# A change to a kernel

A Trainium2 kernel in raw Bass. Each change is traced through the code before it is run; then its result is given, and at the end why.

## The inputs

From the reference program:

~~~python
kernel_name = 'mk_xattn_seq_d2_seqx_r8_dc13a5'
~~~

The reference program's inputs, by name, type and shape:

~~~text
x: float32 [32, 56, 128]
ctx_1024: float32 [32, 1500, 128]
mask_BxS_bf0: bool [32, 56]
L0_xattn_sa_wqkv: float32 [128, 384]
L0_xattn_sa_wproj: float32 [128, 128]
L0_xattn_sa_bproj: float32 [128]
L0_xattn_ed_wkv: float32 [128, 256]
L0_xattn_ed_wq: float32 [128, 128]
L0_xattn_ed_wproj: float32 [128, 128]
L0_xattn_ed_bproj: float32 [128]
L0_xattn_ff_w1: float32 [128, 512]
L0_xattn_ff_b1: float32 [512]
L0_xattn_ff_w2: float32 [512, 128]
L0_xattn_ff_b2: float32 [128]
L0_xattn_ln1_g: float32 [128]
L0_xattn_ln1_b: float32 [128]
L0_xattn_ln2_g: float32 [128]
L0_xattn_ln2_b: float32 [128]
L0_xattn_ln3_g: float32 [128]
L0_xattn_ln3_b: float32 [128]
L1_xattn_attn_norm_w: float32 [128]
L1_xattn_to_qkv_w: float32 [128, 3072]
L1_xattn_to_out_w: float32 [1024, 128]
L1_xattn_persist_mem: float32 [16, 16, 64]
L1_xattn_mem_pool_norm_w: float32 [128]
L1_xattn_to_mem_tokens_w: float32 [128, 128]
L1_xattn_ff_norm_w: float32 [128]
L1_xattn_ff_w1: float32 [128, 682]
L1_xattn_ff_b1: float32 [682]
L1_xattn_ff_w2: float32 [341, 128]
L1_xattn_ff_b2: float32 [128]
~~~

## The kernel

This version passes the check below. Parts that the changes do not touch are left out, as marked.

~~~python
from contextlib import ExitStack
import numpy as np
import concourse.bass as bass
from concourse import mybir
F32 = mybir.dt.float32
F16 = mybir.dt.float16
BF16 = mybir.dt.bfloat16
I32 = mybir.dt.int32
ALU = mybir.AluOpType
ACT = mybir.ActivationFunctionType
AX = mybir.AxisListType
B, T, C = 32, 56, 128
J = 1500
H0, D0 = 16, 8
H1, D1 = 16, 64
NPAIR = B // 2
TP = 64
# ... lines 18 to 21 left out
U = 4
DFF, DFFP = 341, 384
PREFIX, NM = 32, 16
NK1 = T + 1 + PREFIX - NM
EPS0, EPS1 = 1e-5, 1.1920929e-07
def constants():
    p = np.arange(128)
    ident = np.eye(128, dtype=np.float32)
# ... lines 30 to 36 left out
    causal1 = np.zeros((128, NK1), np.float32)
# ... lines 38 to 48 left out
def program(nc, dram):
    ctx = ExitStack()
    with ctx:
        def sb(name, shape, dt=F32):
            return ctx.enter_context(nc.sbuf_tensor(name + "_sb", shape, dt))
        def sem(name):
            return ctx.enter_context(nc.semaphore(name))
        ps_a = ctx.enter_context(nc.psum_tensor("ps_a", [128, 1024], F32))
        ps_b = ctx.enter_context(nc.psum_tensor("ps_b", [128, 1024], F32))
        ps_c = ctx.enter_context(nc.psum_tensor("ps_c", [128, 1024], F32))
        ps_d = ctx.enter_context(nc.psum_tensor("ps_d", [128, 1024], F32))
        banks = [(ps_a, ps_b, ps_c, ps_d)[n // 2][:, 512 * (n % 2):512 * (n % 2) + 512] for n in range(8)]
        const = sb("const", [128, CONST_WIDTH])
        at = 0
        ident = const[:, at:at + 128]; at += 128
# ... lines 64 to 67 left out
        causal1 = const[:, at:at + NK1]; at += NK1
# ... lines 69 to 72 left out
        x_all = sb("x_all", [128, NPAIR, C])
        on_all = sb("on_all", [128, B, TP])
        pool_all = sb("pool_all", [128, B])
        NJ = H1 // 2
        w_qk1 = sb("w_qk1", [128, 2, 1024])
        w_v1 = sb("w_v1", [128, 1024])
        w_out1 = sb("w_out1", [128, NJ, C])
        w_mem = sb("w_mem", [128, C])
        w_up1 = sb("w_up1", [128, 6, 128])
        w_down1 = sb("w_down1", [128, 3, C])
        cols1 = sb("cols1", [128, 3 + 6])
        row_b1 = sb("row_b1", [128, C])
        persist_k = sb("persist_k", [128, NJ, NM])
        loaded1 = sem("loaded1")
        n_loads1 = 16 * 9
        early = ExitStack()
        def sbe(name, shape, dt=F32):
            return early.enter_context(nc.sbuf_tensor(name + "_sb", shape, dt))
# ... lines 91 to 96 left out
        rstd = sbe("rstd", [128, NPAIR])
# ... lines 98 to 106 left out
        def sbm(name, shape, dt=F32):
            return self_only.enter_context(nc.sbuf_tensor(name + "_sb", shape, dt))
# ... lines 109 to 115 left out
        context_in = [sem(f"cross_context_in{r}") for r in range(3)]
        def load_context(sp, b, r):
            sp.dma_start(context[r][:], dram["ctx"][b].rearrange("(p k) c -> p k c", k=KT)).then_inc(context_in[r], 16)
        loaded = sem("loaded")
        steps_counted = sem("steps_counted")
# ... lines 121 to 129 left out
        def rsqrt(ve, link, y, v, tmp, eps):
            link(nc.vector.tensor_scalar(v, v, eps, None, ALU.add))
            rsqrt_guess(link, y, v)
            for _ in range(3):
                rsqrt_step(link, y, v, tmp)
        def chain(eng, semaphore, base, per):
            count = [0]
            def link(ins):
                count[0] += 1
                ins.then_inc(semaphore, 1)
                eng.wait_ge(semaphore, base + count[0])
# ... lines 141 to 144 left out
        x_clear, x_loaded = sem("x_clear"), sem("x_loaded")
# ... lines 146 to 151 left out
        Q = {n: context_in if n == "context_in" else [sem(f"cross_{n}{r}") for r in range(3)] if n.endswith("_in") else sem("cross_" + n) for n in per}
        ln_chain, sum_chain, cleared = sem("ln_chain"), sem("sum_chain"), sem("cleared")
        NLN = 9
        A = {n: sem("rows_" + n) for n in ("z_ready", "zt_done", "xn3_ready", "xn1_ready", "z2_ready", "z2t_done",
                                           "xq_ready", "q2_done", "q_high", "q_high_out", "q_low", "q_low_out", "scales_ready")}
        ln_rows = sem("ln_rows")
        NLINKS_SELF = 17 + 2 + 2 + 11
        queries_in = [sem(f"cross_queries_in{r}") for r in range(2)]
        def context_sums(pool, b, r):
            link, ends = chain(pool, sum_chain, b * 3, 3)
            rows = context[r]
# ... lines 163 to 168 left out
        def context_normed(r, first=0, end=KT):
# ... lines 170 to 175 left out
        def context_deviation(pool, b):
            link, ends = chain(pool, ln_chain, b * NLN, NLN)
            mu, var, tmp, rstd = ln[:, 0, :], ln[:, 1, :], ln[:, 3, :], ln[:, 4, :]
# ... lines 179 to 187 left out
            nc.gpsimd.tensor_tensor(ln[:, 5, :], mu, rstd, ALU.mult).then_inc(Q["stats_ready"], 1)
            ends()
        with self_only, ExitStack() as p1:
            def sb1(name, shape, dt=F32):
                return p1.enter_context(nc.sbuf_tensor(name + "_sb", shape, dt))
# ... lines 193 to 206 left out
            NIT = NPAIR // U
# ... lines 208 to 211 left out
            S = {n: sem("self_" + n) for n in names}
            dve1 = sem("dve1")
# ... lines 214 to 218 left out
            with nc.Block() as block:
# ... lines 220 to 253 left out
                def _(pe):
# ... lines 255 to 272 left out
                    pe.wait_ge(A["xn1_ready"], NIT)
# ... lines 274 to 280 left out
                    def scores0(i, u):
# ... lines 282 to 290 left out
                        for b2 in range(2):
                            for half in range(2):
                                rows = slice(64 * half, 64 * half + 64)
# ... lines 294 to 362 left out
                def _(act):
# ... lines 364 to 368 left out
                    def keys_out(i):
                        act.wait_ge(S["k_done"], i + 1)
                        nc.scalar.copy(k0[:], banks[5]).then_inc(S["k0_ready"], 1)
                    def queries_out(i):
                        act.wait_ge(S["q_done"], i + 1)
                        nc.scalar.mul(q0[:], banks[4], float(C) ** -0.5).then_inc(S["q0_ready"], 1)
                    for i in range(NIT):
# ... lines 376 to 385 left out
                        for step in range(U + 2):
# ... lines 387 to 393 left out
                            for part in range(2) if u >= 0 else []:
# ... lines 395 to 397 left out
                                nc.scalar.copy(e0_t[u % 2][:, 4 * part:4 * part + 4, :],
                                               banks[3 + 4 * part].rearrange("p (c t) -> p c t", c=4)).then_inc(S["et_ready"], 1)
# ... lines 400 to 402 left out
                        nc.scalar.copy(o0_t[:], banks[1]).then_inc(S["o0t_ready"], 1)
# ... lines 404 to 406 left out
                def _(pool):
                    nc.gpsimd.memset(x_all[:], 0.0).then_inc(x_clear, 1)
# ... lines 409 to 445 left out
                def _(ve):
# ... lines 447 to 463 left out
                    for q in range(NIT):
                        ve.wait_ge(A["xn3_ready"], q + 1)
                        nc.vector.tensor_scalar(xn[:, q, 0, :], banks[q], cols[:, 0:1], cols[:, 1:2], ALU.mult,
                                                ALU.add).then_inc(A["xn1_ready"], 1)
# ... lines 468 to 481 left out
                    def rows_counted(first, end):
                        for n in range(first, end):
                            ins = nc.vector.bn_stats(stats[:, n, :], r1[:, n, :])
                        row_link(ins)
                        for n in range(first, end):
                            ins = nc.vector.bn_aggr(meanvar[:, n, :], stats[:, n, :])
                        row_link(ins)
                    for i in range(NIT):
# ... lines 490 to 511 left out
                        for u in range(U):
# ... lines 513 to 516 left out
                            if u == 1:
                                wait("v_done")
                                nc.vector.tensor_tensor(v_wide[:].rearrange("p n c h d -> p (n c) h d"),
                                                        ps_d[:, :].rearrange("p (n h d) -> p n h d", h=2, d=D0),
                                                        own_half.unsqueeze(1).unsqueeze(3).broadcast_to([128, 16 * U, 2, D0]),
                                                        ALU.mult).then_inc(S["v_ready"], 1)
# ... lines 523 to 540 left out
                        nc.vector.tensor_tensor(o0[:].rearrange("p (n d) -> p n d", d=D0),
                                                banks[0].rearrange("p (n d) -> p n d", d=D0),
                                                s_sum[:].rearrange("p u h -> p (u h)").unsqueeze(2).broadcast_to([128, U * H0, D0]),
                                                ALU.mult).then_inc(S["o0_ready"], 1)
# ... lines 545 to 547 left out
        with ExitStack() as p2:
            def sb2(name, shape, dt=F32):
                return p2.enter_context(nc.sbuf_tensor(name + "_sb", shape, dt))
# ... lines 551 to 577 left out
            keys_filled = [sem(f"keys_filled{r}") for r in range(3)]
            NG = NPAIR // U
            first_queries = sem("first_queries")
# ... lines 581 to 588 left out
            o_chain = sem("o_chain")
            m_chain = sem("m_chain")
# ... lines 591 to 623 left out
            with nc.Block() as block:
# ... lines 625 to 655 left out
                def _(sp):
                    def fill_keys(r):
                        sp.dma_start(keys[r][3:128:PARTS, :, 0:J], dram["ones"]).then_inc(keys_filled[r], 16)
# ... lines 659 to 706 left out
                def _(pe):
# ... lines 708 to 726 left out
                    def emit(b, r, has):
# ... lines 728 to 739 left out
                        def rows_turn(q):
                            pe.wait_ge(A["z2_ready"], q + 1)
                            if q > 0:
                                pe.wait_ge(A["q_low"], q)
                            for u in range(U):
                                last = nc.tensor.transpose(ps_d[:, 128 * u:128 * u + 128], z2[:, U * q + u, :], ident)
                            last.then_inc(A["z2t_done"], 1)
# ... lines 747 to 767 left out
                        for s in range(KT):
# ... lines 769 to 832 left out
                            if has(-1) and s == O_BACK:
                                wait("o_rows_ready", -1, 1)
                                alone(pe)
                                nc.tensor.transpose(misc[:, 0:T], o_rows[:], ident[0:T, 0:T]).then_inc(Q["o_rows_t_done"], 1)
                            if has(1) and s == NEG:
# ... lines 838 to 842 left out
                                nc.tensor.transpose(misc[0:8, 0:2 * T], neg_max[:], ident[0:2 * T, 0:2 * T]).then_inc(Q["neg_t_done"], 1)
# ... lines 844 to 852 left out
                def _(act):
# ... lines 854 to 857 left out
                    def rows_turned(q):
                        act.wait_ge(A["z2t_done"], q + 1)
                        nc.scalar.activation(xq[:, q, :], ps_d[:, 0:512], ACT.Identity, bias=cols[:, 3:4],
                                             scale=cols[:, 2:3]).then_inc(A["xq_ready"], 1)
                    def rows_normed(q):
                        for n in range(U * q, U * q + U):
                            ins = nc.scalar.activation(z2[:, n, :], r1[:, n, :], ACT.Identity, bias=newton[:, n:n + 1],
                                                       scale=rstd[:, n:n + 1])
                        ins.then_inc(A["z2_ready"], 1)
# ... lines 867 to 872 left out
                    def queries_high(q):
                        act.wait_ge(A["q2_done"], q + 1)
                        nc.scalar.mul(q_half(q, 0), ps_d[:, 0:512], float(C) ** -0.5).then_inc(A["q_high"], 1)
# ... lines 876 to 880 left out
                    def emit(b, r, has):
# ... lines 882 to 887 left out
                        for s in range(KT):
# ... lines 889 to 898 left out
                            if s > 0 and has(0):
                                wait("scores_done", 0, s + 1)
                                wait("pv_done", 0, s - 1)
                                nc.scalar.activation(probs[s % 2][:].rearrange("p (e n) -> p e n", e=2),
                                                     halves(ps_a[:, :]), ACT.Exp).then_inc(Q["probs_ready"], 1)
# ... lines 904 to 906 left out
                            if has(4) and s == SUM:
                                wait("pool_done", 4, 1)
                                nc.scalar.copy(pool_all[:, b + 4:b + 5], misc[:, 0:1]).then_inc(Q["pooled"], 1)
                            if s == 0 and has(0):
                                wait("scores_done", 0, s + 1)
                                wait("pv_done", 0, s - 1)
                                nc.scalar.activation(probs[s % 2][:].rearrange("p (e n) -> p e n", e=2),
                                                     halves(ps_a[:, :]), ACT.Exp).then_inc(Q["probs_ready"], 1)
# ... lines 915 to 930 left out
                def _(ve):
                    nc.vector.memset(xs_t[:, J:JP], 0.0).then_inc(cleared, 1)
                    row_link, _ = chain(ve, ln_rows, NLINKS_SELF, 0)
                    def rows_normed(q):
                        for n in range(U * q, U * q + U):
                            ins = nc.vector.tensor_scalar(z2[:, n, :], r1[:, n, :], meanvar[:, n, 0:1], rstd[:, n:n + 1],
                                                          ALU.subtract, ALU.mult)
                        ins.then_inc(A["z2_ready"], 1)
                    def queries_low(q):
                        ve.wait_ge(A["q_high"], q + 1)
                        nc.vector.scalar_tensor_tensor(q_half(q, 1), ps_d[:, 0:512], float(C) ** -0.5, q_half(q, 0),
                                                       ALU.mult, ALU.subtract).then_inc(A["q_low"], 1)
# ... lines 943 to 953 left out
                    def clear(first, end):
                        for r in range(first, end):
# ... lines 956 to 959 left out
                            nc.vector.memset(keys[r][:, :, J:JP], 0.0).then_inc(cleared, 1)
                    def emit(b, r, has):
# ... lines 962 to 969 left out
                        for s in range(KT):
# ... lines 971 to 982 left out
                            if has(-1) and s == O_ROWS:
# ... lines 984 to 987 left out
                                rows = o_rows[:].rearrange("p (e q h d) -> p e q h d", e=2, q=4, h=2)
# ... lines 989 to 1016 left out
        with ExitStack() as p3:
            def sb3(name, shape, dt=F32):
                return p3.enter_context(nc.sbuf_tensor(name + "_sb", shape, dt))
            NB = 2 * U
            NIT = NPAIR // U
            NKM = T + 1
            SC = 4 * NK1
            half_gate_b = sb3("half_gate_b", [128, 3])
            ident16 = sb3("ident16", [128, 128], BF16)
            causal16 = sb3("causal16", [128, 4, NK1], BF16)
            mem_rows = sb3("mem_rows", [B, C])
            mem_cols = sb3("mem_cols", [128, B])
            mem_t = sb3("mem_t", [128, B])
            mem_k = sb3("mem_k", [128, NJ, B])
            st_all = sb3("st_all", [128, NPAIR + 1, 6])
            mv_all = sb3("mv_all", [128, NPAIR + 1, 2])
            ms_all = sb3("ms_all", [128, 3, NPAIR + 1])
            xm = sb3("xm", [128, B, TP])
            half_one = sb3("half_one", [128, 1])
            st1 = sb3("st1", [128, U, 6])
            mv1 = sb3("mv1", [128, U, 2])
            ms1 = sb3("ms1", [128, 3, U])
            h = sb3("h", [128, U, C])
            normed = sb3("normed", [128, U, C])
            NTURN = 4
# ... lines 1042 to 1051 stand in the diff
            o1_t = [sb3(f"o1_t{n}", [128, NJ, 128]) for n in range(U)]
            h_t = sb3("h_t", [128, U * 128])
            gate_e = sb3("gate_e", [128, 3, U * 128])
            y = sb3("y", [128, U, C])
            per3 = dict(turn_done=16, turn_read=16, sines=16, rotated=16, v_done=NB, v_ready=NB, s_done=2 * U,
# ... lines 1057 to 1059 left out
            names = ["h_ready", "hn_ready", "ht_done", "ht_ready", "down_done", "y_ready", *per3]
            R = {n: sem("segment_" + n) for n in names}
            stored = sem("stored")
            loaded_v = sem("loaded_v")
            persist_ready = sem("persist_ready")
# ... lines 1065 to 1070 stand in the diff
            WEIGHTED = {2: ((0, 0),), 3: ((0, 1),), 5: ((1, 0),), 6: ((1, 1),), 8: ((2, 0),), 9: ((2, 1),), 11: ((3, 0), (3, 1))}
# ... lines 1072 to 1077 stand in the diff
                    if not isinstance(value, int) or value > 0:
                        eng.wait_ge(R[n], value)
                return wait
            def up_banks(i, m):
                return (banks[2 * m], banks[2 * m + 1]) if i == NIT - 1 else (banks[6], banks[7])
            def slice_of(n):
                return n // 4 % 2, n % 4 + 4 * (n // 8)
            def scores1(u):
                return (ps_a, ps_b)[u % 2][:, :].rearrange("p (r n) -> p r n", r=2)[:, :, 0:SC].rearrange(
                    "p r (j k) -> p r j k", j=4)
            def s1_view(u, half):
                return s1[u][:, 8 * half:8 * half + 8, :].rearrange("p (r j) k -> p r j k", r=2)
            def top1(u, half):
                return s1_max[:, u, 8 * half:8 * half + 8].rearrange("p (r j) -> p r j", r=2)
            with nc.Block() as block:
                @block.sync
                def _(sp):
                    for b2 in range(NB):
                        sp.dma_start(v1[NKM:NK1, b2, :], dram["persist_v"]).then_inc(loaded_v, 16)
                    sp.wait_ge(loaded_v, 16 * NB)
                    sp.sem_inc(stored, 1)
                    for i in range(NIT):
# ... lines 1100 to 1102 left out
                                         y[64 * b2:64 * b2 + T, :, :]).then_inc(stored, 16)
                    sp.wait_ge(stored, 32 * NIT + 1)
                @block.gpsimd
                def _(pool):
# ... lines 1107 to 1113 stand in the diff
                        for n in range(16):
                            wait("turn_read", n + 1)
                            kind, j = slice_of(n)
                            dst = k1[:, j, :, 0:T] if kind else q1[:, j, :].rearrange("p (b t) -> p b t", t=TP)[:, :, 0:T]
                            a, b = turn_a[n % NTURN], turn_b[n % NTURN]
                            nc.gpsimd.tensor_tensor(b[:], b[:], sin[:, 0:T].unsqueeze(1).broadcast_to([128, NB, T]), ALU.mult
                                                    ).then_inc(R["sines"], 1)
                            wait("sines", n + 1)
                            nc.gpsimd.tensor_tensor(dst, a[:], b[:], ALU.add).then_inc(R["rotated"], 1)
                    def softmax(i):
                        wait = waiter3(pool, i)
                        def normalise(u):
                            wait("sum_ready", u + 1)
                            nc.gpsimd.tensor_tensor(s1[u][:], s1[u][:],
                                                    s1_sum[:, u, :].unsqueeze(2).broadcast_to([128, 16, NK1]),
                                                    ALU.mult).then_inc(R["e_normal"], 1)
                        for u in range(U):
# ... lines 1131 to 1134 left out
                            nc.gpsimd.tensor_tensor(s1_view(u, 1), s1_view(u, 1),
                                                    top1(u, 1).unsqueeze(3).broadcast_to([128, 2, 4, NK1]),
# ... lines 1137 to 1139 left out
                    rotate(0)
                    for i in range(NIT):
                        softmax(i)
                        if i + 1 < NIT:
# ... lines 1144 to 1150 stand in the diff
                            last = nc.tensor.matmul(banks[4 + q][:, 128 * u:128 * u + 128],
# ... lines 1152 to 1181 stand in the diff
                    def values1(i, u, half):
                        wait = waiter3(pe, i)
                        if u > 0:
                            wait("v_ready", 2 * u + half - 1)
                        else:
                            wait("o_ready", 2 * U, -1)
                        rows = xm[:, NB * i + 2 * u:NB * i + 2 * u + 2, :].rearrange("p b t -> p (b t)")
                        nc.tensor.matmul(banks[4 + half], rows, w_v1[:, 512 * half:512 * half + 512], start=True, stop=True
                                         ).then_inc(R["v_done"], 1)
# ... lines 1191 to 1261 left out
                    def mlp_up(i, m):
# ... lines 1263 to 1265 left out
                        elif i < NIT - 1:
# ... lines 1267 to 1271 left out
                    def mlp_down(i):
                        wait = waiter3(pe, i)
                        wait("up_ready", 3)
                        for u in range(U):
                            for m in range(3):
                                last = nc.tensor.matmul(banks[6][:, 128 * u:128 * u + 128], gate_e[:, m, 128 * u:128 * u + 128],
                                                        w_down1[:, m, :], start=(m == 0), stop=(m == 2))
                        last.then_inc(R["down_done"], 1)
                    def mlp(i, n):
                        if n == HT_AT:
                            mlp_turned(i)
                        if n in UP_AT:
# ... lines 1284 to 1293 stand in the diff
                        wait = waiter3(pe, i)
                        for half in range(2):
                            wait("rotated", 8 + 8 * half)
                            for u in range(U):
                                scores(i, half, u)
                                if i > 0 and half == 0:
                                    values1(i, u // 2, u % 2)
                        for n in range(16):
                            for u in OUT.get(n, ()) if i > 0 else ():
                                out(i - 1, u)
                            if i + 1 < NIT:
                                projected(i + 1, n)
                            late = LATE_VALUES.get(n, ()) if i > 0 else ()
                            for u, half in late[:1]:
                                values1(i, u, half)
                            for u, part in TURNED.get(n, ()):
                                turned(i, u, part)
                            for u, half in late[1:]:
                                values1(i, u, half)
                            for u, half in WEIGHTED.get(n, ()):
                                weighted(i, u, half)
                            if i > 0:
                                mlp(i - 1, n + EARLIER * (i == NIT - 1))
                    for u in range(U):
                        out(NIT - 1, u)
                    for n in range(16):
                        mlp(NIT - 1, n)
# ... lines 1321 to 1333 stand in the diff
                        for b2 in range(2):
                            ins = nc.scalar.copy(v1[0:NKM, 2 * u + b2, 512 * half:512 * half + 512],
                                                 banks[4 + half][64 * b2:64 * b2 + NKM, :])
                        ins.then_inc(R["v_ready"], 1)
                    def exp1(i, u):
# ... lines 1339 to 1341 left out
                        nc.scalar.activation(s1[u][:], s1[u][:], ACT.Exp, scale=float(D1) ** -0.5).then_inc(R["e_ready"], 1)
                    def turned(i, u, part):
# ... lines 1344 to 1347 left out
                        nc.scalar.copy(e1_t[u % 2][:, 4 * part:4 * part + 4, :],
                                       banks[2 + part % 2][0:NK1, :].rearrange("p (n t) -> p n t", n=4)).then_inc(R["et_ready"], 1)
                    def weighted(i, u, half):
# ... lines 1351 to 1353 left out
                        nc.scalar.copy(o1_t[u][:, 4 * half:4 * half + 4, :],
                                       banks[4 + half].rearrange("p (n t) -> p n t", n=4)).then_inc(R["o_ready"], 1)
                    def mlp(i, n):
                        wait = waiter3(act, i)
                        if n == HT_AT:
                            wait("ht_done")
                            nc.scalar.activation(h_t[:], banks[6], ACT.Identity, scale=cols1[:, 2:3]).then_inc(R["ht_ready"], 1)
                        if n in UP_AT:
                            m = UP_AT.index(n)
                            wait("up_done", m + 1)
                            nc.scalar.activation(gate_e[:, m, :], up_banks(i, m)[1], ACT.Tanh,
                                                 bias=half_gate_b[:, m:m + 1], scale=0.5).then_inc(R["gate_tanh"], 1)
# ... lines 1366 to 1373 stand in the diff
                            values1(i, u // 2, u % 2)
                        for u in range(U + 1):
                            if u < U:
                                wait("s_top", u + 1)
# ... lines 1378 to 1380 left out
                        for n in range(16):
                            late = LATE_VALUES.get(n, ()) if i > 0 else ()
                            for u, half in late[:1]:
                                values1(i, u, half)
                            for u, part in TURNED.get(n, ()):
                                turned(i, u, part)
                            for u, half in late[1:]:
                                values1(i, u, half)
                            for u, half in WEIGHTED.get(n, ()):
                                weighted(i, u, half)
                            if i > 0:
                                mlp(i - 1, n + EARLIER * (i == NIT - 1))
                    for n in range(16):
                        mlp(NIT - 1, n)
# ... lines 1395 to 1440 stand in the diff
                        wait = waiter3(ve, i)
                        link = tail[i][0]
                        ms, rstd, tmp = ms1[:, 0, :], ms1[:, 1, :], ms1[:, 2, :]
                        if n == NORM_AT[0]:
                            wait("out_done", U)
                            nc.vector.tensor_tensor(h[:], banks[7].rearrange("p (u c) -> p u c", u=U),
                                                    x_all[:, U * i:U * i + U, :], ALU.add).then_inc(R["h_ready"], 1)
                            wait("h_ready")
                            for u in range(U):
                                ins = nc.vector.bn_stats(st1[:, u, :], h[:, u, :])
                            link(ins)
                        if n == NORM_AT[1]:
                            for u in range(U):
                                ins = nc.vector.bn_aggr(mv1[:, u, :], st1[:, u, :])
                            link(ins)
                            link(nc.vector.tensor_tensor(ms, mv1[:, :, 0], mv1[:, :, 0], ALU.mult))
                            link(nc.vector.tensor_tensor(ms, ms, mv1[:, :, 1], ALU.add))
                        if n == NORM_AT[2]:
                            rsqrt(ve, link, rstd, ms, tmp, EPS1)
                        if n == NORM_AT[3]:
                            for u in range(U):
                                ins = nc.vector.tensor_scalar(normed[:, u, :], h[:, u, :], ms1[:, 1, u:u + 1], None, ALU.mult)
                            ins.then_inc(R["hn_ready"], 1)
                    def mlp(i, n):
                        wait = waiter3(ve, i)
                        link, ends = tail[i]
                        if n - 1 in UP_AT:
# ... lines 1468 to 1472 left out
                            nc.vector.scalar_tensor_tensor(g, up, cols1[:, 3 + m:4 + m], g, ALU.add,
                                                           ALU.mult).then_inc(R["up_ready"], 1)
# ... lines 1475 to 1484 left out
                    def memory_keys(i):
                        main[i][0](nc.vector.tensor_copy(k1[:, :, :, T:NKM], mem_k[:, :, NB * i:NB * i + NB].unsqueeze(3)))
# ... lines 1487 to 1496 left out
                    def softmax(i):
                        wait = waiter3(ve, i)
                        link, ends = main[i]
                        def total(u):
                            wait("e_ready", u + 1)
                            link(nc.vector.reduce_sum(s1_sum[:, u, :], s1[u][:], AX.X))
                            link(nc.vector.scalar_tensor_tensor(s1_sum[:, u, :], s1[u][:, :, T], float(NM - 1), s1_sum[:, u, :],
                                                                ALU.mult, ALU.add))
                            nc.vector.reciprocal(s1_sum[:, u, :], s1_sum[:, u, :]).then_inc(R["sum_ready"], 1)
                        for u in range(U):
                            wait("s_done", u + 1)
                            link(nc.vector.reduce_max(top1(u, 0), scores1(u), AX.X))
                            nc.vector.tensor_tensor(s1_view(u, 0), scores1(u),
                                                    top1(u, 0).unsqueeze(3).broadcast_to([128, 2, 4, NK1]),
                                                    ALU.subtract).then_inc(R["s_read"], 1)
                        for u in range(U):
                            wait("s_done", U + u + 1)
                            nc.vector.reduce_max(top1(u, 1), scores1(u), AX.X).then_inc(R["s_top"], 1)
                            if u >= 2:
                                total(u - 2)
# ... lines 1517 to 1525 stand in the diff
                            memory_keys(i + 1)
                        for n in range(16):
                            if i + 1 < NIT:
                                rotate(i + 1, n)
                            if i > 0:
                                mlp_normed(i - 1, n + EARLIER * (i == NIT - 1))
                                mlp(i - 1, n + EARLIER * (i == NIT - 1))
                    for n in range(16):
                        mlp_normed(NIT - 1, n)
                        mlp(NIT - 1, n)
# ... lines 1536 to 1539 left out
INPUTS = {
    "x": ("x", lambda a: a),
    "ctx": ("ctx_1024", lambda a: a),
    "mask": ("mask_BxS_bf0", lambda a: as_words(a).reshape(1, B, T)),
# ... lines 1544 to 1598 left out
~~~

## The check

Each version is built for the chip and then run in the instruction-level simulator with its race detector on. The run must end, and the outputs must be finite and agree with the reference within bounds. A version can fail by a data race, a semaphore race, a deadlock, NaN or inf, wrong values, a read of memory that it has not written, or a refusal by the build. The simulator fills memory that was never written with NaN and refuses most reads of bytes that still belong to an earlier tile.

## Change 1, to the kernel above

~~~diff
--- before.py
+++ after.py
@@ -1042,10 +1042,11 @@
             turn_a = [sb3(f"turn_a{n}", [128, NB, T]) for n in range(NTURN)]
             turn_b = [sb3(f"turn_b{n}", [128, NB, T]) for n in range(NTURN)]
             q1 = sb3("q1", [128, NJ, U * 128])
-            normed_all = q1[:, 0:4, :].rearrange("p q (u c) -> p (q u) c", u=U)
             k1 = sb3("k1", [128, NJ, NB, NK1])
             v1 = sb3("v1", [NK1, NB, 1024])
             s1 = [sb3(f"s1_{u}", [128, 16, NK1]) for u in range(U)]
+            normed_all = [s1[q // 2][:].rearrange("p h k -> p (h k)")[:, 512 * (q % 2):512 * (q % 2) + 512].rearrange(
+                "p (u c) -> p u c", u=U) for q in range(NIT)]
             s1_max = sb3("s1_max", [128, U, 16])
             s1_sum = sb3("s1_sum", [128, U, 16])
             e1_t = [sb3(f"e1_t{n}", [NK1, 16, 128]) for n in range(2)]
@@ -1065,6 +1066,7 @@
             tail_chain, main_chain = sem("tail_chain"), sem("main_chain")
             mem_pe, mem_dve = sem("mem_pe"), sem("mem_dve")
             head_pe, head_act, head_dve = sem("head_pe"), sem("head_act"), sem("head_dve")
+            head_x, head_turned = sem("head_x"), sem("head_turned")
             NTAIL, NMAIN = 2 + 2 + 11 + 3 + 1, 1 + U + 2 * U
             TURNED = {0: ((0, 0), (0, 1)), 1: ((0, 2), (0, 3)), 2: ((1, 0), (1, 1)), 3: ((1, 2), (1, 3)), 5: ((2, 0), (2, 1)),
                       6: ((2, 2), (2, 3)), 8: ((3, 0), (3, 1)), 9: ((3, 2), (3, 3))}
@@ -1072,6 +1074,13 @@
             NORM_AT, HT_AT, UP_AT, DOWN_AT, OUT = (2, 3, 4, 5), 7, (8, 10, 12), 14, {0: (0, 1), 1: (2, 3)}
             LATE_VALUES = {0: ((2, 0), (2, 1)), 1: ((3, 0), (3, 1))}
             ROW_AT, Y_AT, EARLIER = 6, 15, 2
+            FIRST_VALUES = {n: (n - 6) for n in range(6, 14)}
+            FIRST_TURNS = {11: 1, 12: 2, 13: 3}
+            MEM = U
+            def stat_of(pair):
+                return pair if pair < U else pair + 1
+            def turn_bank(q):
+                return banks[(4, 6, 7, 6)[q]]
             def waiter3(eng, i):
                 def wait(n, k=1, d=0):
                     value = (i + d) * per3.get(n, 1) + k
@@ -1107,7 +1116,6 @@
                     pool.wait_ge(loaded1, n_loads1)
                     nc.gpsimd.tensor_copy(k1[:, :, :, NKM:NK1], persist_k[:].unsqueeze(2).broadcast_to([128, NJ, NB, NM])
                                           ).then_inc(persist_ready, 1)
-                    pool.wait_ge(head_pe, 8)
                     nc.gpsimd.memset(q1[:].rearrange("p j (b t) -> p (j b) t", t=TP)[:, :, T:TP], 0.0).then_inc(persist_ready, 1)
                     def rotate(i):
                         wait = waiter3(pool, i)
@@ -1144,7 +1152,7 @@
                             rotate(i + 1)
                 @block.tensor
                 def _(pe):
-                    nc.tensor.transpose(ps_a[0:B, 0:128], pool_all[:], ident).then_inc(mem_pe, 1)
+                    nc.tensor.transpose(ps_b[0:B, 0:128], pool_all[:], ident).then_inc(mem_pe, 1)
                     for q in range(4):
                         for u in range(U):
                             pair = U * q + u
@@ -1152,30 +1160,36 @@
                                                     on_all[:, 2 * pair:2 * pair + 2, :].rearrange("p b t -> p (b t)"),
                                                     w_projx[:], start=True, stop=True)
                         last.then_inc(head_pe, 1)
-                    pe.wait_ge(mem_dve, 1)
-                    nc.tensor.transpose(ps_a[:, 512:512 + B], mem_rows[:], ident[0:B, 0:B]).then_inc(mem_pe, 1)
-                    pe.wait_ge(mem_dve, 2)
-                    pe.wait_ge(loaded1, n_loads1)
-                    nc.tensor.matmul(ps_b[:, 0:B], w_mem[:], mem_cols[:], start=True, stop=True).then_inc(mem_pe, 1)
-                    for q in range(4):
+                    def rows_turn(q):
                         pe.wait_ge(head_dve, q + 1)
+                        if q > 0:
+                            pe.wait_ge(head_x, 4)
+                        if q == 3:
+                            pe.wait_ge(head_act, 2)
                         for u in range(U):
-                            last = nc.tensor.transpose(banks[4 + q][:, 128 * u:128 * u + 128], normed_all[:, U * q + u, :], ident)
-                        last.then_inc(head_pe, 1)
-                    pe.wait_ge(mem_dve, 3)
-                    pe.wait_ge(loaded1, n_loads1)
-                    for j in range(NJ):
-                        last = nc.tensor.matmul(ps_b[:, 512 + B * j:512 + B * j + B], w_qk1[:, 1, 128 * j:128 * j + 128],
-                                                mem_t[:], start=True, stop=True)
-                    last.then_inc(mem_pe, 1)
-                    pe.wait_ge(mem_dve, 5)
-                    pe.wait_ge(head_act, 4)
+                            last = nc.tensor.transpose(turn_bank(q)[:, 128 * u:128 * u + 128], normed_all[q][:, u, :], ident)
+                        last.then_inc(head_turned, 1)
+                    def memory(n):
+                        if n == 0:
+                            pe.wait_ge(mem_dve, 1)
+                            nc.tensor.transpose(ps_b[:, 128:128 + B], mem_rows[:], ident[0:B, 0:B]).then_inc(mem_pe, 1)
+                        if n == 1:
+                            pe.wait_ge(mem_dve, 2)
+                            nc.tensor.matmul(ps_b[:, 192:192 + B], w_mem[:], mem_cols[:], start=True, stop=True).then_inc(mem_pe, 1)
+                        if n == 3:
+                            pe.wait_ge(mem_dve, 3)
+                            for j in range(NJ):
+                                last = nc.tensor.matmul(ps_b[:, 512 + B * j:512 + B * j + B], w_qk1[:, 1, 128 * j:128 * j + 128],
+                                                        mem_t[:], start=True, stop=True)
+                            last.then_inc(mem_pe, 1)
                     def projected(i, n):
                         wait = waiter3(pe, i)
                         if n >= 2:
                             wait("turn_read", n - 1)
                         elif i > 0:
                             wait("s_copied", 3, -1)
+                        if n == 0:
+                            pe.wait_ge(head_act, i + 1)
                         kind, j = slice_of(n)
                         nc.tensor.matmul(banks[n % 2][:, 0:NB * T], w_qk1[:, kind, 128 * j:128 * j + 128],
                                          xm[:, NB * i:NB * i + NB, 0:T], start=True, stop=True).then_inc(R["turn_done"], 1)
@@ -1284,10 +1298,18 @@
                             mlp_up(i, UP_AT.index(n))
                         if n == DOWN_AT:
                             mlp_down(i)
+                    pe.wait_ge(loaded1, n_loads1)
+                    rows_turn(0)
                     for n in range(16):
                         projected(0, n)
-                        if n % 2 == 1:
-                            values1(0, n // 4, n // 2 % 2)
+                        memory(n)
+                        if n in FIRST_VALUES:
+                            if n == 6:
+                                pe.wait_ge(mem_dve, 4)
+                                pe.wait_ge(head_x, 4)
+                            values1(0, FIRST_VALUES[n] // 2, FIRST_VALUES[n] % 2)
+                        if n in FIRST_TURNS:
+                            rows_turn(FIRST_TURNS[n])
                     pe.wait_ge(persist_ready, 2)
                     pe.wait_ge(loaded_v, 16 * NB)
                     for i in range(NIT):
@@ -1321,13 +1343,12 @@
                 @block.scalar
                 def _(act):
                     act.wait_ge(loaded1, n_loads1)
-                    for q in range(4):
-                        act.wait_ge(head_pe, 4 + q + 1)
+                    def rows_turned(q):
+                        act.wait_ge(head_turned, q + 1)
                         nc.scalar.activation(xm[:, NB * q:NB * q + NB, 0:T],
-                                             banks[4 + q].rearrange("p (b t) -> p b t", t=TP)[:, :, 0:T],
+                                             turn_bank(q).rearrange("p (b t) -> p b t", t=TP)[:, :, 0:T],
                                              ACT.Identity, scale=cols1[:, 0:1]).then_inc(head_act, 1)
-                    act.wait_ge(head_act, 4)
-                    act.wait_ge(mem_dve, 5)
+                    rows_turned(0)
                     def values1(i, u, half):
                         wait = waiter3(act, i)
                         wait("v_done", 2 * u + half + 1)
@@ -1366,8 +1387,11 @@
                             wait("gate_tanh", m + 1)
                             nc.scalar.activation(gate_e[:, m, :], gate_e[:, m, :], ACT.Identity,
                                                  bias=half_one[:, 0:1], scale=0.5).then_inc(R["gate_half"], 1)
-                    for n in range(8):
-                        values1(0, n // 2, n % 2)
+                    for n in range(16):
+                        if n in FIRST_VALUES:
+                            values1(0, FIRST_VALUES[n] // 2, FIRST_VALUES[n] % 2)
+                        if n in FIRST_TURNS:
+                            rows_turned(FIRST_TURNS[n])
                     for i in range(NIT):
                         wait = waiter3(act, i)
                         for u in range(U if i > 0 else 0):
@@ -1395,46 +1419,66 @@
                 @block.vector
                 def _(ve):
                     link, _ = chain(ve, sem("mem_chain"), 0, 0)
-                    link(nc.vector.memset(st_all[:, NPAIR, :], 1.0))
+                    link(nc.vector.memset(st_all[:, MEM, :], 1.0))
                     link(nc.vector.memset(half_one[:], 0.5))
                     link(nc.vector.memset(xm[:, :, T:TP], 0.0))
                     ve.wait_ge(mem_pe, 1)
-                    link(nc.vector.tensor_scalar(mem_rows[:], ps_a[0:B, 0:128], 1.0 / J, None, ALU.mult))
-                    nc.vector.bn_stats(st_all[0:B, NPAIR, :], mem_rows[:])
-                    for q in range(4):
+                    link(nc.vector.tensor_scalar(mem_rows[:], ps_b[0:B, 0:128], 1.0 / J, None, ALU.mult))
+                    nc.vector.bn_stats(st_all[0:B, MEM, :], mem_rows[:])
+                    def rows_added(q):
                         ve.wait_ge(head_pe, q + 1)
                         rows = x_all[:, U * q:U * q + U, :]
-                        link(nc.vector.tensor_tensor(rows, banks[4 + q].rearrange("p (u c) -> p u c", u=U), rows, ALU.add))
-                    for pair in range(NPAIR):
-                        ins = nc.vector.bn_stats(st_all[:, pair, :], x_all[:, pair, :])
-                    link(ins)
-                    for pair in range(NPAIR + 1):
-                        ins = nc.vector.bn_aggr(mv_all[:, pair, :], st_all[:, pair, :])
-                    link(ins)
-                    ms, rstd, tmp = ms_all[:, 0, :], ms_all[:, 1, :], ms_all[:, 2, :]
-                    link(nc.vector.tensor_tensor(ms, mv_all[:, :, 0], mv_all[:, :, 0], ALU.mult))
-                    link(nc.vector.tensor_tensor(ms, ms, mv_all[:, :, 1], ALU.add))
-                    rsqrt(ve, link, rstd, ms, tmp, EPS1)
-                    nc.vector.tensor_scalar(mem_rows[:], mem_rows[:], ms_all[0:B, 1, NPAIR:NPAIR + 1], None, ALU.mult
+                        nc.vector.tensor_tensor(rows, banks[4 + q].rearrange("p (u c) -> p u c", u=U), rows, ALU.add).then_inc(head_x, 1)
+                    def rows_counted(q):
+                        ve.wait_ge(head_x, q + 1)
+                        for pair in range(U * q, U * q + U):
+                            ins = nc.vector.bn_stats(st_all[:, stat_of(pair), :], x_all[:, pair, :])
+                        link(ins)
+                    def scales(first, end):
+                        for n in range(first, end):
+                            ins = nc.vector.bn_aggr(mv_all[:, n, :], st_all[:, n, :])
+                        link(ins)
+                        ms, rstd, tmp = ms_all[:, 0, first:end], ms_all[:, 1, first:end], ms_all[:, 2, first:end]
+                        link(nc.vector.tensor_tensor(ms, mv_all[:, first:end, 0], mv_all[:, first:end, 0], ALU.mult))
+                        link(nc.vector.tensor_tensor(ms, ms, mv_all[:, first:end, 1], ALU.add))
+                        rsqrt(ve, link, rstd, ms, tmp, EPS1)
+                    def rows_normed(q):
+                        for pair in range(U * q, U * q + U):
+                            ins = nc.vector.tensor_scalar(normed_all[q][:, pair % U, :], x_all[:, pair, :],
+                                                          ms_all[:, 1, stat_of(pair):stat_of(pair) + 1], None, ALU.mult)
+                        ins.then_inc(head_dve, 1)
+                    def memory(n):
+                        if n == 0:
+                            ve.wait_ge(mem_pe, 2)
+                            ve.wait_ge(loaded1, n_loads1)
+                            nc.vector.tensor_scalar(mem_cols[:], ps_b[:, 128:128 + B], cols1[:, 1:2], None, ALU.mult).then_inc(mem_dve, 1)
+                            link(nc.vector.tensor_scalar(half_gate_b[:], cols1[:, 6:9], 0.5, None, ALU.mult))
+                            link(nc.vector.tensor_copy(ident16[:], ident))
+                            link(nc.vector.tensor_copy(causal16[:], causal1.unsqueeze(1).broadcast_to([128, 4, NK1])))
+                        if n == 1:
+                            ve.wait_ge(mem_pe, 3)
+                            nc.vector.tensor_copy(mem_t[:], ps_b[:, 192:192 + B]).then_inc(mem_dve, 1)
+                            ve.wait_ge(mem_dve, 3)
+                            nc.vector.tensor_scalar(xm[:, :, T:NKM], mem_t[:].unsqueeze(2), float(NM), None, ALU.mult).then_inc(mem_dve, 1)
+                        if n == 4:
+                            ve.wait_ge(mem_pe, 4)
+                            nc.vector.tensor_copy(mem_k[:], ps_b[:, 512:768].rearrange("p (j b) -> p j b", j=NJ)).then_inc(mem_dve, 1)
+                            ve.wait_ge(mem_dve, 5)
+                    def others(n):
+                        if n in (0, 1, 2):
+                            rows_added(n + 1)
+                        if n in (3, 4, 5):
+                            rows_counted(n - 2)
+                        if n == 6:
+                            scales(U + 1, NPAIR + 1)
+                        if n in (7, 8, 9):
+                            rows_normed(n - 6)
+                    rows_added(0)
+                    rows_counted(0)
+                    scales(0, U + 1)
+                    rows_normed(0)
+                    nc.vector.tensor_scalar(mem_rows[:], mem_rows[:], ms_all[0:B, 1, MEM:MEM + 1], None, ALU.mult
                                             ).then_inc(mem_dve, 1)
-                    for pair in range(NPAIR):
-                        ins = nc.vector.tensor_scalar(normed_all[:, pair, :], x_all[:, pair, :], ms_all[:, 1, pair:pair + 1],
-                                                      None, ALU.mult)
-                        if pair % U == U - 1:
-                            ins.then_inc(head_dve, 1)
-                    ve.wait_ge(mem_pe, 2)
-                    ve.wait_ge(loaded1, n_loads1)
-                    nc.vector.tensor_scalar(mem_cols[:], ps_a[:, 512:512 + B], cols1[:, 1:2], None, ALU.mult).then_inc(mem_dve, 1)
-                    link(nc.vector.tensor_scalar(half_gate_b[:], cols1[:, 6:9], 0.5, None, ALU.mult))
-                    link(nc.vector.tensor_copy(ident16[:], ident))
-                    link(nc.vector.tensor_copy(causal16[:], causal1.unsqueeze(1).broadcast_to([128, 4, NK1])))
-                    ve.wait_ge(mem_pe, 3)
-                    nc.vector.tensor_copy(mem_t[:], ps_b[:, 0:B]).then_inc(mem_dve, 1)
-                    ve.wait_ge(mem_dve, 3)
-                    nc.vector.tensor_scalar(xm[:, :, T:NKM], mem_t[:].unsqueeze(2), float(NM), None, ALU.mult).then_inc(mem_dve, 1)
-                    ve.wait_ge(mem_pe, 4)
-                    nc.vector.tensor_copy(mem_k[:], ps_b[:, 512:768].rearrange("p (j b) -> p j b", j=NJ)).then_inc(mem_dve, 1)
-                    ve.wait_ge(mem_dve, 5)
                     tail = [chain(ve, tail_chain, i * NTAIL, NTAIL) for i in range(NIT)]
                     main = [chain(ve, main_chain, i * NMAIN, NMAIN) for i in range(NIT)]
                     def mlp_normed(i, n):
@@ -1517,9 +1561,12 @@
                         total(U - 2)
                         total(U - 1)
                         ends()
-                    memory_keys(0)
                     for n in range(16):
+                        if n == 15:
+                            memory_keys(0)
                         rotate(0, n)
+                        memory(n)
+                        others(n)
                     for i in range(NIT):
                         softmax(i)
                         if i + 1 < NIT:
~~~

### Trace

1. The diff, in order.
 - `normed_all` moves from a view of `q1` to four views of `s1[0]` and `s1[1]`.
 - Semaphores `head_x`, `head_turned` are new.
 - New tables: `FIRST_VALUES`, `FIRST_TURNS`, `MEM = 4`, `stat_of`, `turn_bank` (banks 4, 6, 7, 6).
 - Pool loses `wait_ge(head_pe, 8)` before the `q1` memset.
 - PE: memory transposes go to `ps_b` (banks 2, 3); row turns and memory steps are spread through `projected(0, n)`; waits on `mem_dve` 5 and `head_act` 4 go; `head_act, i + 1` is added.
 - ACT: turns are split, and its `head_act` 4 and `mem_dve` 5 waits go.
 - DVE: the head is split into `rows_added`, `rows_counted`, `scales`, `rows_normed`, `memory`, `others`; `memory_keys(0)` moves to n = 15.

2. Shapes of the new views. NK1 = 56+1+32-16 = 73, so `s1[u]` has 16*73 = 1168 floats per partition. The slices end at 1024, and 512 splits into u=4, c=128. q = 0, 1 use `s1[0]`, and q = 2, 3 use `s1[1]`. No tile is added, so SBUF does not grow.

3. Can the `s1` views be overwritten early? DVE `rows_normed(q)` writes them and PE `rows_turn(q)` reads them after `head_dve` q+1. The next writer is `softmax(0)` on DVE, after `s_done`. PE issues all of `rows_turn(0..3)` before the score matmuls, and the Trainium skill's TensorE page says matmuls complete in program order, so a score completion implies the turns have read. Pool and ACT touch `s1` only after DVE's subtractions.

4. Pool's removed wait. `q1` no longer holds normed rows. The memset writes columns T:TP and the rotation writes 0:T. Nothing reads `q1` before the scores, after `persist_ready` 2. The removed wait guarded only the old alias.

5. Start of the PE queue. The pool transpose writes bank 2, then the projections write banks 4 to 7 with `head_pe` 1..4. `rows_turn(0)` needs `head_dve` 1. On DVE: `rows_added(0)` (`head_pe` 1, `head_x` 1), `rows_counted(0)` (waits `head_x` 1), `scales(0, 5)`, `rows_normed(0)`. DVE needs only `mem_pe` 1 first. The turn overwrites bank 4 after `rows_added(0)` read it, since `head_dve` 1 follows. ACT waits `head_turned` 1, writes `xm` for batches 0..7, and gives `head_act` 1; `projected(0, 0)` waits for it. No cycle.

6. Statistics indices. `stat_of`: pairs 0..3 to 0..3, pairs 4..15 to 5..16, memory at 4. `scales(0, 5)` covers the first four and memory; `scales(5, 17)` covers the other twelve. Entry 4 was set to 1.0 on all partitions by a linked memset, then `bn_stats` rewrote 0:B. That `bn_stats` carries no increment; the later linked `bn_stats` of `rows_counted(0)` follows it on the strict FIFO queue, as with the unlinked members of each loop. The mean square and rsqrt run on slices `first:end`, all written. `rows_normed` reads column `stat_of(pair)`, matching.

7. Memory path. `mem_dve` goes 1 (scaled rows), 2 (`mem_cols`), 3 (`mem_t`), 4 (`xm` column T), 5 (`mem_k`), all from DVE.
 - PE `memory(0)` waits 1 and writes bank 2 columns 128:160; DVE's read of columns 0:128 finished earlier.
 - PE `memory(1)` waits 2, which DVE gives after `rotate(0, 0)`.
 - PE `memory(3)` waits 3, given after `rotate(0, 1)`; it writes bank 3.
 - DVE `memory(4)` waits `mem_pe` 4, issued after `projected(0, 3)`.
 Each PE write to bank 2 follows DVE's previous read, so no collision. PE has waited `loaded1` before all of these, covering `w_mem` and `w_qk1`.

8. First values. At n = 6 PE waits `mem_dve` 4 and `head_x` 4. `values1(0, 0, 0)` writes bank 4, which ACT read before `head_act` 1; bank 5 was read by `rows_added(1)`. The operand `xm` rows 0..7 have 0:T from ACT, T from DVE, T+1:TP from the linked memset. n = 6..13 gives indices 0..7, all eight halves. For index 7, PE waits `v_ready` 6, from ACT's index 5 at n = 11. ACT then does `rows_turned(1)`, needing `head_turned` 2, which PE issues at n = 11. The orders agree.

9. Later turns. n = 11: `rows_turn(1)` into bank 6 waits `head_dve` 2 (DVE n = 7) and `head_x` 4 (DVE n = 2), so `rows_added(2)` has left bank 6. n = 12: bank 7. n = 13: bank 6 again, waiting `head_act` 2, after ACT's read. DVE at n = 9 needs only `projected(0, 9)`, so `head_dve` 4 precedes PE's wait at 13.

10. Could later block users meet ACT's reads of banks 6 and 7? `projected(1, 0)` waits `head_act` 2, `projected(2, 0)` 3, `projected(3, 0)` 4, each before the `xm` rows it reads. `out(0, u)` writes bank 7 in i = 1, ahead of the wait for 3. Its operand `o1_t` comes from ACT's `weighted`, behind `rows_turned(3)` on a strict FIFO queue, so a wait on that product covers it; the body of `out` is left out.

11. Removed `mem_dve` 5. `ident16`, `causal16` and `half_gate_b` are linked in DVE `memory(0)`, before increments 3 and 4, and PE waits for 4. ACT inherits this from `v_done`. DVE's bank 3 read at n = 4 is ordered before PE's `ps_b` scores, because `projected(0, 15)` waits `turn_read` 14.

12. Does `memory_keys(0)` at DVE n = 15 arrive before the first scores read `k1[..., T]`? `scores(0, 0, 0)` waits `rotated` 8 in printed lines, and `turn_read` 14 came from `rotate(0, 13)`, before the key copy. But the score for u = 0 fills `ps_a`, both bank 0 and bank 1, where slices 14 and 15 still await `rotate`. The kernel before the change had the same need, so a correct `scores` must hold for `turn_read` 16. `rotate(0, 15)` follows the linked `memory_keys(0)`, so that same hold orders the key copy. The body is left out; an existing bank hazard forces the wait.

13. The copy reads `mem_k`, written at n = 4, with DVE waiting `mem_dve` 5. `main[0]`'s first link is still this copy, so chain counts hold.

14. Weighing. No count, bank or index disagrees, and the interleaving has no cycle. The riskiest access is the first score's read of `k1` column T, closed by the bank 0/1 hold that must cover `turn_read` 16, ahead of which stands `if n == 15: memory_keys(0)`. The residual risk lies in the unprinted bodies. The forecast is a pass.

Verdict before the run: it passes the check (chance of passing: 83 in 100).

### Result

The version passed the check. It also gave the right result on a Trainium2 chip.

## Why change 1 passed

A near version read memory that it had not written, or went out of bounds:

~~~text
RuntimeError: Attempt to read data for sbuf tensor st_all_sb (id: 93) accessed memory that's potentially conflicting with
  - q_split_sb (line 90, 
~~~

From that version to this one:

~~~diff
--- before.py
+++ after.py
@@ -1420,5 +1420,5 @@
                 def _(ve):
                     link, _ = chain(ve, sem("mem_chain"), 0, 0)
-                    link(nc.vector.memset(st_all[:, NPAIR, :], 1.0))
+                    link(nc.vector.memset(st_all[:, MEM, :], 1.0))
                     link(nc.vector.memset(half_one[:], 0.5))
                     link(nc.vector.memset(xm[:, :, T:TP], 0.0))
@@ -1563,8 +1563,9 @@
                         ends()
                     for n in range(16):
+                        if n == 15:
+                            memory_keys(0)
                         rotate(0, n)
                         memory(n)
                         others(n)
-                    memory_keys(0)
                     for i in range(NIT):
                         softmax(i)
~~~

The easiest place to break was the memory row's move inside `st_all`. Its statistics cover only partitions 0:32: `nc.vector.bn_stats(st_all[0:B, MEM, :], mem_rows[:])`, with B = 32. Yet `scales(0, U + 1)` runs `bn_aggr(mv_all[:, n, :], st_all[:, n, :])` over all 128 partitions for n = 0..4, and `MEM = U` is 4. `stat_of` sends pairs 0..3 to 0..3 and pairs 4..15 to 5..16, so no pair writes slot 4. Partitions 32..127 of that slot are filled only by the linked `memset(st_all[:, MEM, :], 1.0)`.

The near version cleared `st_all[:, NPAIR, :]`, slot 16, which pair 15 overwrites anyway, and left 96 partitions of slot 4 unwritten. Its message names a read of `st_all_sb` overlapping `q_split_sb`, an earlier tensor's bytes. The message is cut and names no instruction; the reader is likely that `bn_aggr` at n = 4. The kernel before the change kept memset, `bn_stats` and scale all at NPAIR, so the fill matched.

The deciding rule is the check's, seen in the message: most reads of bytes still belonging to an earlier tensor are refused until they have been written, as this read of `st_all_sb` was. The chip result is stated for this version; none is given for the near version.

The trace in hindsight. Step 6 decided it: "Entry 4 was set to 1.0 on all partitions by a linked memset" states the fill that the near version lacks, though step 14 ranked another access as riskiest. The repair's other difference, the place of `memory_keys(0)`, bears on that access and, as printed, not on `st_all`. 

Step 12 infers a hold in the left-out body of `scores`, and step 10 leans on the left-out `out`. Step 9's "needs only `projected(0, 9)`" rests on the unprinted `rotate`, which may also await Pool. The pass settles for the simulator that this version showed no deadlock or race at those places; it does not show which unprinted wait does the work.

To carry over. When a row written on only some partitions moves to a new index, check that the full-width fill moved with it, if a later instruction reads that index on all 128 partitions.
